# A change to a kernel

A Trainium2 kernel in Tile for eight cores. Each change is traced through the code before it is run; then its result is given, and at the end why.

## The inputs

From the reference program:

~~~python
kernel_name = 'mk_prb_d1_jaxref_r2_9d93a5'
~~~

The reference program's inputs, by name, type and shape, before any split over the cores:

~~~text
L0_attn_x: bfloat16 [2, 4096, 512]
L0_attn_A_ssm: bfloat16 [512, 16]
L0_attn_B_ssm: bfloat16 [512, 16]
L0_attn_C_ssm: bfloat16 [512, 16]
L0_attn_D_ssm: bfloat16 [512]
L0_attn_scale1: bfloat16 [512]
L0_attn_scale2: bfloat16 [512]
L0_attn_w1: bfloat16 [512, 2048]
L0_attn_b1: bfloat16 [2048]
L0_attn_w2: bfloat16 [2048, 512]
L0_attn_b2: bfloat16 [512]
L0_ffn_w_gate: bfloat16 [1408, 512]
L0_ffn_w_up: bfloat16 [1408, 512]
L0_ffn_w_down: bfloat16 [512, 1408]
~~~

## The kernel

This version passes the check below.

~~~python
import ml_dtypes
import numpy as np
import concourse.bass as bass
from concourse import mybir
from concourse.libnrt import (
    PhysicalAddress,
    get_dma_mask_from_physical,
    logical_to_physical_core_id,
)
BF = mybir.dt.bfloat16
F32 = mybir.dt.float32
U16 = mybir.dt.uint16
ALU = mybir.AluOpType
AF = mybir.ActivationFunctionType
AX = mybir.AxisListType.X
ET = mybir.EngineType
ALL = [list(range(8))]
def input_shard_spec():
    all8 = ("core_a", "core_b", "hbm")
    return {
        "L0_attn_x": ("core_a", ("core_b", "hbm"), None),
        "L0_attn_A_ssm": (all8, None),
        "L0_attn_B_ssm": (all8, None),
        "L0_attn_C_ssm": (all8, None),
        "L0_attn_D_ssm": (all8,),
        "L0_attn_scale1": (all8,),
        "L0_ffn_w_gate": ("core_a", ("core_b", "hbm")),
        "L0_ffn_w_up": ("core_a", ("core_b", "hbm")),
        "L0_ffn_w_down": (all8, None),
    }
def _consts():
    eye = np.eye(128, dtype=np.float32)
    mats = np.zeros((128, 128 + 128 + 8 + 512), np.float32)
    mats[:, 0:128] = eye
    mats[:, 128:256] = eye[::-1]
    for p in range(128):
        mats[p, 256 + p // 16] = 1.0
        for m in range(8):
            mats[p, 264 + m * 64:264 + (m + 1) * 64] = 1.0 if m == p // 16 else 0.0
    f = np.zeros((128, 20 + 128 + 129 + 128), np.float32)
    f[:, 0] = -np.arange(128)
    f[:, 2:4] = -1.0 / 512
    f[:, 4:6] = 1.0 / 512
    f[:, 6:8] = 1e-5
    f[:, 8:10] = 1e-6
    f[:, 10:14] = -0.5
    f[:, 14] = -1.0
    f[:, 15] = 1.0
    dt = np.exp(np.linspace(np.log(0.001), np.log(0.1), 16)).astype(np.float32)
    f[:, 20:148] = np.tile(dt, 8)[None]
    f[:, 148:277] = -np.arange(129, dtype=np.float32)[None]
    f[:, 277:405] = eye
    return mats.astype(ml_dtypes.bfloat16), f
def kernel(tc, ins, outs):
    nc = tc.nc
    full = lambda t: t[tuple(slice(None) for _ in t.shape)]
    ins = {k: full(v) for k, v in ins.items()}
    outs = [full(o) for o in outs]
    V, S, G, PE = nc.vector, nc.scalar, nc.gpsimd, nc.tensor
    x_d = ins["L0_attn_x"][0]
    out = outs[0].rearrange("b s d -> (b s) d")
    mats_np, f_np = _consts()
    mats_d = nc.inline_tensor(mats_np)
    f_d = nc.inline_tensor(f_np)
    kr_d = nc.dram_tensor("kr_d", [256, 64], BF)
    land = nc.dram_tensor("land_d", [8, 8, 128, 512], BF)
    from contextlib import ExitStack
    with ExitStack() as es:
        P = es.enter_context(tc.sbuf_pool(name="main", bufs=1))
        ps = es.enter_context(tc.psum_pool(name="ps", bufs=1))
        es.enter_context(tc.manual_schedule(engines={ET.PE, ET.DVE, ET.Activation, ET.Pool, ET.SP}))
        def psum(tag, shape, dt=F32):
            bufs = {"gu": 4, "tp": 2, "mm": 2}[tag]
            return ps.tile(shape, dt, tag=tag, name=tag, bufs=bufs)
        def T(shape, dt=BF, name=None, tag=None, bufs=1):
            return P.tile(shape, dt, name=name, tag=tag or name, bufs=bufs)
        TT, TS = V.tensor_tensor, V.tensor_scalar
        GT = G.tensor_tensor
        act = S.activation
        wraw = T([88, 2, 2, 4, 128], name="wraw", tag="w1")
        for a, k in enumerate(("w_gate", "w_up")):
            (nc.sync, nc.scalar)[a].dma_start(out=wraw[:, :, a], in_=ins[f"L0_ffn_{k}"].rearrange("(u p n) h -> p u n h", u=2, n=4))
        xs = T([128, 8, 512], name="xs")
        xv = x_d.rearrange("(c p) d -> p c d", p=128)
        cm = T([128, mats_np.shape[1]], name="cm")
        cf = T([128, f_np.shape[1]], F32, name="cf")
        nc.sync.dma_start(out=xs[:, 0:2], in_=xv[:, 0:2])
        nc.scalar.dma_start(out=cf[:], in_=f_d[:, :])
        nc.scalar.dma_start(out=cm[:], in_=mats_d[:, :])
        nc.sync.dma_start(out=xs[:, 2:4], in_=xv[:, 2:4])
        nc.sync.dma_start(out=xs[:, 4:8], in_=xv[:, 4:8])
        ident, flip, mask8 = cm[:, 0:128], cm[:, 128:256], cm[:, 256:264]
        maskx = cm[:, 264:776]
        negj = cf[:, 0:1]
        cneg, c512, ceps, ceps6, chalf = (cf[:, 2 * i:2 * i + 2] for i in range(1, 6))
        cm1, c1 = cf[:, 14:15], cf[:, 15:16]
        dtr = cf[:, 20:148]
        iota, idf = cf[:, 148:277], cf[:, 277:405]
        abc = T([8, 3, 128], name="abc")
        for i, k in enumerate("ABC"):
            G.dma_start(out=abc[:, i], in_=ins[f"L0_attn_{k}_ssm"].rearrange("(g m) n -> g (m n)", m=8))
        s1g = T([8, 8], name="s1g")
        G.dma_start(out=s1g[:], in_=ins["L0_attn_scale1"].rearrange("(g m) -> g m", m=8))
        ds = T([1, 2, 64], name="ds")
        G.dma_start(out=ds[:, 0], in_=ins["L0_attn_D_ssm"].unsqueeze(0))
        G.dma_start(out=ds[:, 1], in_=ins["L0_attn_scale1"].unsqueeze(0))
        abrd = T([128, 1024], name="abrd", tag="sc0", bufs=2)
        G.dma_start(out=abrd[:], in_=ins["L0_attn_A_ssm"].rearrange("d n -> (d n)").unsqueeze(0).broadcast_to([128, 1024]))
        wgu_t = T([128, 2, 8, 704], name="wgu", tag="wgu")
        wgu = [wgu_t[:, u] for u in range(2)]
        xnp = T([128, 8, 4, 16, 8], name="xnp")
        xqT = T([128, 4, 1024], name="xqT")
        us = T([128, 8, 8, 64], name="us", tag="us")
        ur = T([128, 8, 512], name="ur", tag="ur")
        vp = T([128, 8, 8, 128], name="vp", tag="big1")
        D0 = T([128, 8, 2, 32], F32, name="D0", tag="hT7")
        kr = T([128, 2, 64], name="kr")
        si = T([128, 8, 2, 32], name="si")
        def scales(amax, np_, n, tag, bufs=1):
            s = T([128, n], name=f"s_{tag}", bufs=bufs)
            r = T([128, n], name=f"r_{tag}", bufs=bufs)
            TS(s[0:np_], amax, 1.0 / 6.0, 1e-12, op0=ALU.mult, op1=ALU.max)
            with nc.allow_low_precision("block scale reciprocal"):
                V.reciprocal(r[0:np_], s[0:np_])
            return s, r
        def round4(xr, m):
            TS(m.bitcast(U16), xr.bitcast(U16), 0x7FFF, None, op0=ALU.bitwise_and)
            TS(m, m, 64.0, 96.0, op0=ALU.mult, op1=ALU.max)
            TT(xr, xr, m, op=ALU.add)
            TT(xr, xr, m, op=ALU.subtract)
        def gather(dst, src):
            with tc.collective(replica_groups=ALL, shared_outs=[dst], sems=1) as cc:
                inc = cc.remote_dma_broadcast_einops(dst, src, remote_sem=cc.sems[0], repeat="R p f -> S p R f")
                cc.wait_inc(cc.sems[0], inc, acquire=[dst])
        def exchange(dst, src):
            with tc.collective(replica_groups=ALL, shared_outs=[dst], sems=1) as cc:
                inc = cc.remote_dma_broadcast_einops(dst, src, remote_sem=cc.sems[0], rearrange="R p S f -> S p R f")
                cc.wait_inc(cc.sems[0], inc, acquire=[dst])
        def w_quant(u):
            raw = wraw[:, u].rearrange("p a n (b j) -> p (a n b) j", j=16)
            wam = T([88, 64], F32, name="wam", bufs=2)
            V.tensor_reduce(wam[:], raw, axis=AX, op=ALU.max, apply_absolute_value=True)
            s, r = scales(wam[:], 88, 64, "w", 2)
            wx = T([88, 1024], name="wx", tag="sc0", bufs=2)
            wm = T([88, 1024], name="wm", tag="sc1", bufs=2)
            wq = T([88, 1024], name="wq", tag="sc2", bufs=2)
            TT(wx[:].rearrange("p (b j) -> p b j", j=16), raw, r[0:88].unsqueeze(2).broadcast_to([88, 64, 16]), op=ALU.mult)
            round4(wx[:], wm[:])
            TT(wq[:].rearrange("p (c j b) -> p c b j", b=8, j=16), wx[:].rearrange("p (c b j) -> p c b j", b=8, j=16), s[0:88].rearrange("p (c b) -> p c b", b=8).unsqueeze(3).broadcast_to([88, 8, 8, 16]), op=ALU.mult)
            return wq
        def w_send(u, wq):
            wT = T([128, 2, 16, 22], name="wT", tag=("hT3", "hT2")[u])
            tp = psum("tp", [128, 2, 4, 88], BF)
            for a in range(2):
                for n in range(4):
                    PE.transpose(tp[:, a, n], wq[:, (a * 4 + n) * 128:(a * 4 + n + 1) * 128], ident[0:88, 0:88])
            for a in range(2):
                S.copy(wT[:, a].rearrange("p (pp n) b -> p n pp b", n=4), tp[:, a].rearrange("p n (b pp) -> p n pp b", pp=4))
            gather(wgu[u], wT[:].rearrange("p a j b -> p (a j b)"))
        nm = T([128, 8], F32, name="nm")
        vs = T([128, 8], F32, name="vs")
        rstd = T([128, 8], F32, name="rstd")
        kk = T([128, 8], F32, name="kk")
        nb = T([128, 8], F32, name="nb")
        def ln_sum(g):
            for c in (2 * g, 2 * g + 1):
                junk = T([128, 512], name="junk", bufs=1)
                act(junk[:], xs[:, c], AF.Identity, scale=-1.0 / 512, accum_out=nm[:, c:c + 1])
        def ln_sq(g):
            for c in (2 * g, 2 * g + 1):
                junk = T([128, 512], name="junk", bufs=1)
                act(junk[:], xs[:, c], AF.Square, bias=nm[:, c:c + 1], accum_out=vs[:, c:c + 1])
            q = slice(2 * g, 2 * g + 2)
            GT(vs[:, q], vs[:, q], c512, op=ALU.mult)
            GT(rstd[:, q], vs[:, q], ceps, op=ALU.add)
            GT(rstd[:, q], rstd[:, q], chalf, op=ALU.pow)
            GT(nb[:, q], nm[:, q], rstd[:, q], op=ALU.mult)
        fks = {}
        def ln_k(g):
            q = slice(2 * g, 2 * g + 2)
            GT(kk[:, q], rstd[:, q], rstd[:, q], op=ALU.mult)
            GT(kk[:, q], kk[:, q], vs[:, q], op=ALU.mult)
            GT(kk[:, q], kk[:, q], ceps6, op=ALU.add)
            GT(kk[:, q], kk[:, q], chalf, op=ALU.pow)
            for c in (2 * g, 2 * g + 1):
                fks[c] = T([128, 128], name="fk", bufs=4)
                GT(fks[c][:], flip, kk[:, c:c + 1].broadcast_to([128, 128]), op=ALU.mult)
        def ln_xn(g):
            for c in (2 * g, 2 * g + 1):
                act(xnp[:, c], xs[:, c].rearrange("p (k b j) -> p k j b", b=8, j=16), AF.Identity, bias=nb[:, c:c + 1], scale=rstd[:, c:c + 1])
        xn_nat = lambda c: xnp[:, c].rearrange("p k j b -> p k b j")
        def flips(g):
            for c in (2 * g, 2 * g + 1):
                fp = psum("mm", [128, 512])
                PE.matmul(fp[:], fks[c][:], xnp[:, c].rearrange("p k j b -> p (k j b)"), start=True, stop=True)
                S.copy(us[:, :, c, :].rearrange("p (k s) (b j) -> p k s b j", s=2, j=16), fp[:].rearrange("p (k j s b) -> p k s b j", k=4, j=16, s=2))
        def x_quant(g):
            cs = slice(2 * g, 2 * g + 2)
            xam = T([128, 64], F32, name="xam", bufs=2)
            V.tensor_reduce(xam[:].rearrange("p (k b) -> p k b", b=8), xnp[:, cs].rearrange("p c k j b -> p (c k) b j"), axis=AX, op=ALU.max, apply_absolute_value=True)
            s, r = scales(xam[:], 128, 64, "x", 2)
            xr = T([128, 1024], name="xr", tag="sc0", bufs=2)
            xm = T([128, 1024], name="xm", tag="sc1", bufs=2)
            xrv = xr[:].rearrange("p (k j b) -> p k j b", j=16, b=8)
            bc = lambda t: t[:].rearrange("p (k b) -> p k b", b=8).unsqueeze(2).broadcast_to([128, 8, 16, 8])
            TT(xrv, xnp[:, cs].rearrange("p c k j b -> p (c k) j b"), bc(r), op=ALU.mult)
            round4(xr[:], xm[:])
            TT(xrv, xrv, bc(s), op=ALU.mult)
            return xr
        def x_tr(g, xr):
            tp = psum("tp", [128, 2, 4, 128], BF)
            for i in range(8):
                PE.transpose(tp[:, i // 4, i % 4], xr[:, i * 128:(i + 1) * 128], ident)
            S.copy(xqT[:, :, g * 256:(g + 1) * 256].rearrange("p k (c t) -> p c k t", c=2), tp[:])
        ea = T([8, 128], F32, name="ea", tag="x1", bufs=4)
        ac = T([8, 2, 128], F32, name="ac")
        om = T([8, 128], F32, name="om")
        rea = T([8, 128], F32, name="rea", tag="x1", bufs=4)
        arow = T([128, 2, 8], F32, name="arow")
        dA128 = T([128, 8], F32, name="dA128")
        mc = T([128, 8, 8], name="mc")
        dsum = T([1, 64], name="dsum")
        ek = T([128, 8, 130], name="ek", tag="hT5")
        abx = T([128, 1024], F32, name="abx", tag="yr")
        toep = T([128, 128, 64], name="toep", tag="big0")
        def par_a():
            act(ea[:], abc[:, 0], AF.Exp)
            GT(ac[:, 0], ea[:], dtr[0:8], op=ALU.mult)
            act(om[:], ac[:, 0], AF.Exp, scale=-1.0)
            act(abx[:], abrd[:], AF.Exp)
            act(rea[:], abc[:, 0], AF.Exp, scale=-1.0)
            GT(om[:], c1[0:8].broadcast_to([8, 128]), om[:], op=ALU.subtract)
            GT(om[:], om[:], rea[:], op=ALU.mult)
            GT(om[:], om[:], abc[:, 1], op=ALU.mult)
            GT(om[:], om[:], abc[:, 2], op=ALU.mult)
            GT(ac[:, 1].rearrange("g (m n) -> g m n", n=16), om[:].rearrange("g (m n) -> g m n", n=16), s1g[:].unsqueeze(2).broadcast_to([8, 8, 16]), op=ALU.mult)
            GT(dsum[:], ds[:, 0], ds[:, 1], op=ALU.mult)
        def par_b():
            arow_p = psum("mm", [128, 2, 8])
            for i in range(2):
                PE.transpose(arow_p[:, i], ac[:, i], idf[0:8, 0:8])
            S.copy(arow[:], arow_p[:])
            act(dA128[:], arow[:, 0], AF.Exp, scale=-128.0)
            GT(mc[:], mask8.unsqueeze(1).broadcast_to([128, 8, 8]), arow[:, 1].unsqueeze(2).broadcast_to([128, 8, 8]), op=ALU.mult)
            for g in range(8):
                act(ek[:, g, 0:129], iota, AF.Exp, scale=arow[:, 0, g:g + 1])
            kp = psum("mm", [128, 64])
            for g in range(8):
                PE.matmul(kp[:, 8 * g:8 * g + 8], ek[:, g, 0:128], mc[:, g], start=(g == 0), stop=False)
                PE.matmul(kp[:, 8 * g:8 * g + 8], ident[0:1, :], dsum[:, 8 * g:8 * g + 8], start=False, stop=(g == 7))
            S.copy(kr[:, 0], kp[:])
            nc.sync.dma_start(out=kr_d[0:127, :], in_=kr[0:127, 1])
            nc.sync.dma_start(out=kr_d[127:255, :], in_=kr[:, 0])
            nc.sync.dma_start(out=toep[:].rearrange("p i m -> p (i m)"), in_=bass.AP(kr_d[:, :].tensor, 0, [[64, 128], [1, 8192]]))
        def par_c():
            av = abx[:].rearrange("p (g q) -> p g q", q=128)
            GT(av, av, dtr.unsqueeze(1).broadcast_to([128, 8, 128]), op=ALU.mult)
            vpa = vp[:]
            vdiag = bass.AP(vpa.tensor, vpa.offset, [list(vpa.ap[0]), [1024, 8], [144, 8], [1, 16]])
            act(vdiag, abx[:].rearrange("p (g m n) -> p g m n", m=8, n=16), AF.Exp, scale=negj)
            G.tensor_copy(D0[:, :, :, 1:32], dA128[:].unsqueeze(2).unsqueeze(3).broadcast_to([128, 8, 2, 31]))
        ucols = ur[:].rearrange("p r (c m) -> p m (r c)", m=64)
        so = T([128, 512], F32, name="so", tag="hT6")
        sm = T([128, 8, 8, 64], name="sm", tag="wd")
        def states():
            zp = psum("mm", [128, 8, 64])
            for g in range(8):
                for m in range(8):
                    PE.matmul(zp[:, g], vp[:, g, m], ucols[:, 8 * g + m], start=(g == 0 and m == 0), stop=(g == 7 and m == 7))
            V.tensor_tensor_scan(so[:], D0[:].rearrange("p a b c -> p (a b c)"), zp[:].rearrange("p a b -> p (a b)"), 0.0, op0=ALU.mult, op1=ALU.add)
            sov = so[:].rearrange("p (g b c) -> p g b c", g=8, b=2)
            for b in range(2):
                TT(si[:, :, b, 1:32], sov[:, :, b, 0:31], arow[:, 1].unsqueeze(2).broadcast_to([128, 8, 31]), op=ALU.mult)
            for g in range(8):
                TT(sm[:, g], si[:, g].rearrange("p b c -> p (b c)").unsqueeze(1).broadcast_to([128, 8, 64]), maskx.rearrange("p (m c) -> p m c", m=8), op=ALU.mult)
        def apply(ys, gs):
            ysv = ys[:].rearrange("p s c m -> p m (s c)")
            for g in gs:
                yp = psum("mm", [128, 8, 64])
                for m in range(8):
                    PE.matmul(yp[:, m], toep[:, :, 8 * g + m], ucols[:, 8 * g + m], start=(m == 0), stop=False)
                PE.matmul(yp[:].rearrange("p m c -> p (m c)"), ek[:, g, 1:129], sm[:, g].rearrange("p m c -> p (m c)"), start=False, stop=True)
                S.copy(ysv[:, 8 * g:8 * g + 8], yp[:])
        def wd_quant():
            dq = []
            for h in range(2):
                raw = wdraw[:, h * 704:(h + 1) * 704].rearrange("p (b j) -> p b j", j=16)
                dam = T([64, 44], F32, name="dam", bufs=2)
                V.tensor_reduce(dam[:], raw, axis=AX, op=ALU.max, apply_absolute_value=True)
                s, r = scales(dam[:], 64, 44, "d", 2)
                dx = T([64, 704], name="dx", tag="sc0", bufs=2)
                dm = T([64, 704], name="dm", tag="sc1", bufs=2)
                dh = T([64, 704], name="dq", tag="sc2", bufs=2)
                TT(dx[:].rearrange("p (b j) -> p b j", j=16), raw, r[0:64].unsqueeze(2).broadcast_to([64, 44, 16]), op=ALU.mult)
                round4(dx[:], dm[:])
                TT(dh[:].rearrange("p (h j b) -> p h b j", h=2, j=16), dx[:].rearrange("p (h b j) -> p h b j", h=2, j=16), s[0:64].rearrange("p (h b) -> p h b", h=2).unsqueeze(3).broadcast_to([64, 2, 22, 16]), op=ALU.mult)
                dq.append(dh)
            return dq
        def wd_send(dq):
            wdT = T([128, 11, 64], name="wdT")
            tp = psum("tp", [128, 11, 64], BF)
            for i in range(11):
                if i == 5:
                    PE.transpose(tp[0:64, 5], dq[0][:, 640:704], ident[0:64, 0:64])
                    PE.transpose(tp[64:128, 5], dq[1][:, 0:64], ident[0:64, 0:64])
                elif i < 5:
                    PE.transpose(tp[:, i], dq[0][:, i * 128:(i + 1) * 128], ident[0:64, 0:64])
                else:
                    PE.transpose(tp[:, i], dq[1][:, i * 128 - 704:i * 128 - 576], ident[0:64, 0:64])
            S.copy(wdT[:], tp[:])
            gather(wd[:], wdT[:].rearrange("p a b -> p (a b)"))
        hs, hTs = {}, {}
        def gate_up(c):
            h = hs[c] = T([128, 1408], name="h", bufs=6)
            for q in range(4):
                half, u = q % 2, q // 2
                gp = psum("gu", [128, 352])
                up = psum("gu", [128, 352])
                for a, pt in enumerate((gp, up)):
                    for k in range(4):
                        PE.matmul(pt[:], xqT[:, k, c * 128:(c + 1) * 128], wgu[u][:, half * 4 + k, a * 352:(a + 1) * 352], start=(k == 0), stop=(k == 3))
                sg = T([128, 352], name="sg", bufs=4)
                act(sg[:], gp[:], AF.Silu)
                ub = T([128, 352], name="ub", bufs=4)
                S.copy(ub[:], up[:])
                qq = half * 2 + u
                TT(h[:, qq * 352:(qq + 1) * 352], sg[:], ub[:], op=ALU.mult)
        def h_quant(c):
            h = hs[c]
            hm = T([128, 1408], name="hm", tag="sc1", bufs=2)
            am = T([128, 88], F32, name="am", bufs=2)
            V.tensor_reduce(am[:], h[:].rearrange("p (q j b) -> p q b j", q=4, j=16), axis=AX, op=ALU.max, apply_absolute_value=True)
            s, r = scales(am[:], 128, 88, "h", bufs=2)
            hv = h[:].rearrange("p (q j b) -> p q j b", q=4, j=16)
            bc = lambda t: t[:].rearrange("p (q b) -> p q b", q=4).unsqueeze(2).broadcast_to([128, 4, 16, 22])
            TT(hv, hv, bc(r), op=ALU.mult)
            round4(h[:], hm[:])
            GT(hv, hv, bc(s), op=ALU.mult)
        def h_tr(c):
            h = hs[c]
            hT = hTs[c] = T([128, 11, 128], name=f"hT{c}")
            for lo, n in ((0, 6), (6, 5)):
                tp = psum("tp", [128, n, 128], BF)
                for i in range(n):
                    PE.transpose(tp[:, i], h[:, (lo + i) * 128:(lo + i + 1) * 128], ident)
                S.copy(hT[:, lo:lo + n], tp[:])
        ss = T([128, 8], F32, name="ss")
        r2 = T([128, 8], F32, name="r2")
        def a_norm(hf):
            x1s, h2s = [], []
            cs = range(4 * hf, 4 * hf + 4)
            for c in cs:
                x1 = T([128, 512], name="x1", bufs=4)
                x1s.append(x1)
                TT(x1[:].rearrange("p (k r b j) -> p k r b j", k=4, r=2, j=16), xnp[:, c].rearrange("p k j (r b) -> p k r b j", r=2), yr[:].rearrange("p (k r) (c b j) -> p c k r b j", r=2, c=8, j=16)[:, c], op=ALU.add)
                junk = T([128, 512], name="junk", bufs=1)
                act(junk[:], x1[:], AF.Square, accum_out=ss[:, c:c + 1])
            sl = slice(4 * hf, 4 * hf + 4)
            GT(r2[:, sl], ss[:, sl], cf[:, 4:5].broadcast_to([128, 4]), op=ALU.mult)
            GT(r2[:, sl], r2[:, sl], cf[:, 8:9].broadcast_to([128, 4]), op=ALU.add)
            GT(r2[:, sl], r2[:, sl], cf[:, 10:14], op=ALU.pow)
            for c, x1 in zip(cs, x1s):
                h2 = T([128, 512], name="h2", tag=("sc0", "sc2")[c % 2], bufs=2)
                h2s.append(h2)
                TS(h2[:], x1[:], r2[:, c:c + 1], None, op0=ALU.mult)
            for k in range(4):
                tp = psum("tp", [128, 4, 128], BF)
                for i in range(4):
                    PE.transpose(tp[:, i], h2s[i][:, k * 128:(k + 1) * 128], ident)
                act(h2T[:, k, hf * 512:(hf + 1) * 512], tp[:].rearrange("p i t -> p (i t)"), AF.Copy, scale=bs[:, 16 + k:17 + k])
            for c, x1 in zip(cs, x1s):
                GT(res[:, c], xs[:, c], b2b[:], op=ALU.add)
                GT(res[:, c], res[:, c], x1[:], op=ALU.add)
        gTs = {}
        def mm1(hf, fs):
            for f in fs:
                pt = psum("mm", [128, 512])
                for k in range(4):
                    PE.matmul(pt[:], w1[:, k, f * 128:(f + 1) * 128], h2T[:, k, hf * 512:(hf + 1) * 512], start=(k == 0), stop=(k == 3))
                act(gTs[hf][:, f], pt[:], AF.Gelu, bias=bs[:, f:f + 1])
        def outp(c, cc):
            pt = psum("mm", [128, 512])
            for f in range(16):
                PE.matmul(pt[:], gTs[c // 4][:, f, (c % 4) * 128:(c % 4 + 1) * 128], w2[:, f], start=(f == 0), stop=False)
            for i in range(11):
                PE.matmul(pt[:], hTs[c][:, i], wd[:].rearrange("p r (i m) -> p i r m", m=64)[:, i], start=False, stop=(i == 10))
            o = T([128, 512], name="o", tag="x1", bufs=4)
            TT(o[:], pt[:], res[:, c], op=ALU.add)
            for arm in tc.SwitchCoreId([ET.Pool, ET.SP], n=128):
                rank = arm.logical % 8
                node = arm.node_id_4 & 1
                phys = lambda k: logical_to_physical_core_id(arm.logical - rank + k, node, trn_type="TRN2")
                if rank:
                    root = phys(0)
                    pa = PhysicalAddress.from_phys(root)
                    cc.remote_dma(land[c, rank], o[:], remote_sem=cc.sems[c], pid=pa.pnc, routing_id=pa.rid, dma_engine_mask=get_dma_mask_from_physical(arm.pa.phys, root))
                else:
                    if c == 0:
                        cc.wait_entry_barrier(synchronizes=[land[:]])
                    tot = sum(bin(get_dma_mask_from_physical(phys(k), arm.pa.phys)).count("1") for k in range(1, 8))
                    cc.wait_inc(cc.sems[c], tot, acquire=[land[c]])
                    nc.sync.dma_start(out=out[c * 128:(c + 1) * 128, :], in_=o[:])
                    ov = out.rearrange("(r c q p) d -> c q r (p d)", r=8, c=8, q=16)[c]
                    nc.sync.dma_start(out=ov[:, 1:8], in_=land[c, 1:8].rearrange("r (q p) d -> q r (p d)", q=16))
        ln_sum(0)
        ln_sum(1)
        ln_sq(0)
        wq0 = w_quant(0)
        ln_sq(1)
        w_send(0, wq0)
        ln_xn(0)
        ln_k(0)
        G.memset(kr[:, 1], 0.0)
        par_a()
        ln_k(1)
        G.memset(D0[:], 0.0)
        G.memset(si[:], 0.0)
        G.memset(vp[:].rearrange("p a b c -> p (a b c)").bitcast(mybir.dt.uint32), 0)
        wq1 = w_quant(1)
        ln_xn(1)
        ln_sum(2)
        ln_sum(3)
        w_send(1, wq1)
        flips(0)
        par_b()
        par_c()
        xr = x_quant(0)
        x_tr(0, xr)
        ln_sq(2)
        ln_sq(3)
        flips(1)
        vec20 = T([20, 128], name="vec20")
        nc.sync.dma_start(out=vec20[0:16, :], in_=ins["L0_attn_b1"].rearrange("(f p) -> f p", p=128))
        nc.sync.dma_start(out=vec20[16:20, :], in_=ins["L0_attn_scale2"].rearrange("(f p) -> f p", p=128))
        b2b = T([128, 512], name="b2b")
        nc.sync.dma_start(out=b2b[:], in_=ins["L0_attn_b2"].unsqueeze(0).broadcast_to([128, 512]))
        wdraw = T([64, 1408], name="wdraw", tag="hT4")
        nc.sync.dma_start(out=wdraw[:], in_=ins["L0_ffn_w_down"])
        w1 = T([128, 4, 2048], name="w1")
        nc.sync.dma_start(out=w1[:], in_=ins["L0_attn_w1"].rearrange("(k p) f -> p k f", p=128))
        bs = T([128, 20], F32, name="bs")
        gate_up(0)
        ln_k(2)
        ln_xn(2)
        flips(2)
        xr = x_quant(1)
        x_tr(1, xr)
        gate_up(1)
        ln_k(3)
        ln_xn(3)
        flips(3)
        exchange(ur[:], us[:].rearrange("p s c m -> p s (c m)"))
        xr = x_quant(2)
        gate_up(2)
        x_tr(2, xr)
        xr = x_quant(3)
        gate_up(3)
        x_tr(3, xr)
        states()
        gate_up(4)
        ys = T([128, 8, 8, 64], name="ys", tag="us")
        apply(ys, range(8))
        yr = T([128, 8, 512], name="yr")
        exchange(yr[:], ys[:].rearrange("p s c m -> p s (c m)"))
        vp20 = psum("tp", [128, 20], BF)
        PE.transpose(vp20[:], vec20[:], ident[0:20, 0:20])
        S.copy(bs[:], vp20[:])
        h_quant(0)
        gate_up(5)
        h_tr(0)
        dq = wd_quant()
        h_quant(1)
        gate_up(6)
        h_tr(1)
        wd = T([128, 8, 704], name="wd")
        wd_send(dq)
        gate_up(7)
        h2T = T([128, 4, 1024], name="h2T", tag="ur")
        res = xs
        w2 = T([128, 16, 512], name="w2", tag="wgu")
        nc.sync.dma_start(out=w2[:], in_=ins["L0_attn_w2"].rearrange("(f p) d -> p f d", p=128))
        gTs[0] = T([128, 16, 512], name="gT0", tag="big0")
        gTs[1] = T([128, 16, 512], name="gT1", tag="big1")
        a_norm(0)
        mm1(0, range(8))
        h_quant(2)
        a_norm(1)
        mm1(0, range(8, 16))
        h_tr(2)
        h_quant(3)
        mm1(1, range(0, 4))
        h_tr(3)
        h_quant(4)
        mm1(1, range(4, 8))
        h_tr(4)
        h_quant(5)
        mm1(1, range(8, 16))
        h_tr(5)
        h_quant(6)
        h_quant(7)
        with tc.collective(replica_groups=ALL, shared_outs=[land[:]], sems=8) as cc:
            outp(0, cc)
            h_tr(6)
            outp(1, cc)
            h_tr(7)
            for c in range(2, 8):
                outp(c, cc)
~~~

## The check

Each version is built for the chip and then run in the instruction-level simulator with its race detector on. The run must end, and the outputs must be finite and agree with the reference within bounds. A version can fail by a data race, a semaphore race, a deadlock, NaN or inf, wrong values, a read of memory that it has not written, or a refusal by the build. The simulator fills memory that was never written with NaN and refuses most reads of bytes that still belong to an earlier tile. Tile gives a tile its slot at its first write; tiles of one tag take their slots in the order in which the code first writes them, while other ready work may be reordered; a deadlock over slots is found when the kernel is built.

## Change 1, to the kernel above

~~~diff
--- before.py
+++ after.py
@@ -111,7 +111,6 @@
         xnp = T([128, 8, 4, 16, 8], name="xnp")
         xqT = T([128, 4, 1024], name="xqT")
         us = T([128, 8, 8, 64], name="us", tag="us")
-        ur = T([128, 8, 512], name="ur", tag="ur")
         vp = T([128, 8, 8, 128], name="vp", tag="big1")
         D0 = T([128, 8, 2, 32], F32, name="D0", tag="hT7")
         kr = T([128, 2, 64], name="kr")
@@ -242,8 +241,9 @@
             S.copy(arow[:], arow_p[:])
             act(dA128[:], arow[:, 0], AF.Exp, scale=-128.0)
             GT(mc[:], mask8.unsqueeze(1).broadcast_to([128, 8, 8]), arow[:, 1].unsqueeze(2).broadcast_to([128, 8, 8]), op=ALU.mult)
-            for g in range(8):
-                act(ek[:, g, 0:129], iota, AF.Exp, scale=arow[:, 0, g:g + 1])
+            prod = T([128, 8, 129], F32, name="prod", tag="ur")
+            GT(prod[:], iota.unsqueeze(1).broadcast_to([128, 8, 129]), arow[:, 0].unsqueeze(2).broadcast_to([128, 8, 129]), op=ALU.mult)
+            act(ek[:, :, 0:129], prod[:], AF.Exp)
             kp = psum("mm", [128, 64])
             for g in range(8):
                 PE.matmul(kp[:, 8 * g:8 * g + 8], ek[:, g, 0:128], mc[:, g], start=(g == 0), stop=False)
@@ -259,7 +259,6 @@
             vdiag = bass.AP(vpa.tensor, vpa.offset, [list(vpa.ap[0]), [1024, 8], [144, 8], [1, 16]])
             act(vdiag, abx[:].rearrange("p (g m n) -> p g m n", m=8, n=16), AF.Exp, scale=negj)
             G.tensor_copy(D0[:, :, :, 1:32], dA128[:].unsqueeze(2).unsqueeze(3).broadcast_to([128, 8, 2, 31]))
-        ucols = ur[:].rearrange("p r (c m) -> p m (r c)", m=64)
         so = T([128, 512], F32, name="so", tag="hT6")
         sm = T([128, 8, 8, 64], name="sm", tag="wd")
         def states():
@@ -310,10 +309,11 @@
             S.copy(wdT[:], tp[:])
             gather(wd[:], wdT[:].rearrange("p a b -> p (a b)"))
         hs, hTs = {}, {}
-        def gate_up(c):
-            h = hs[c] = T([128, 1408], name="h", bufs=6)
-            for q in range(4):
-                half, u = q % 2, q // 2
+        def gate_up(c, u, eng):
+            if c not in hs:
+                hs[c] = T([128, 1408], name="h", bufs=6)
+            h = hs[c]
+            for half in range(2):
                 gp = psum("gu", [128, 352])
                 up = psum("gu", [128, 352])
                 for a, pt in enumerate((gp, up)):
@@ -324,7 +324,7 @@
                 ub = T([128, 352], name="ub", bufs=4)
                 S.copy(ub[:], up[:])
                 qq = half * 2 + u
-                TT(h[:, qq * 352:(qq + 1) * 352], sg[:], ub[:], op=ALU.mult)
+                eng.tensor_tensor(h[:, qq * 352:(qq + 1) * 352], sg[:], ub[:], op=ALU.mult)
         def h_quant(c):
             h = hs[c]
             hm = T([128, 1408], name="hm", tag="sc1", bufs=2)
@@ -412,23 +412,40 @@
         ln_k(0)
         G.memset(kr[:, 1], 0.0)
         par_a()
+        xr0 = x_quant(0)
+        ln_xn(1)
+        x_tr(0, xr0)
+        wq1 = w_quant(1)
         ln_k(1)
+        par_b()
+        gate_up(0, 0, G)
+        w_send(1, wq1)
+        gate_up(1, 0, G)
+        flips(0)
+        flips(1)
         G.memset(D0[:], 0.0)
         G.memset(si[:], 0.0)
         G.memset(vp[:].rearrange("p a b c -> p (a b c)").bitcast(mybir.dt.uint32), 0)
-        wq1 = w_quant(1)
-        ln_xn(1)
+        xr1 = x_quant(1)
         ln_sum(2)
+        x_tr(1, xr1)
+        ln_sq(2)
+        gate_up(2, 0, G)
+        ln_xn(2)
+        ln_k(2)
         ln_sum(3)
-        w_send(1, wq1)
-        flips(0)
-        par_b()
+        ln_sq(3)
+        xr2 = x_quant(2)
+        gate_up(3, 0, G)
+        ln_xn(3)
+        ln_k(3)
         par_c()
-        xr = x_quant(0)
-        x_tr(0, xr)
-        ln_sq(2)
-        ln_sq(3)
-        flips(1)
+        flips(2)
+        flips(3)
+        ur = T([128, 8, 512], name="ur", tag="ur")
+        ucols = ur[:].rearrange("p r (c m) -> p m (r c)", m=64)
+        exchange(ur[:], us[:].rearrange("p s c m -> p s (c m)"))
+        xr3 = x_quant(3)
         vec20 = T([20, 128], name="vec20")
         nc.sync.dma_start(out=vec20[0:16, :], in_=ins["L0_attn_b1"].rearrange("(f p) -> f p", p=128))
         nc.sync.dma_start(out=vec20[16:20, :], in_=ins["L0_attn_scale2"].rearrange("(f p) -> f p", p=128))
@@ -439,65 +456,58 @@
         w1 = T([128, 4, 2048], name="w1")
         nc.sync.dma_start(out=w1[:], in_=ins["L0_attn_w1"].rearrange("(k p) f -> p k f", p=128))
         bs = T([128, 20], F32, name="bs")
-        gate_up(0)
-        ln_k(2)
-        ln_xn(2)
-        flips(2)
-        xr = x_quant(1)
-        x_tr(1, xr)
-        gate_up(1)
-        ln_k(3)
-        ln_xn(3)
-        flips(3)
-        exchange(ur[:], us[:].rearrange("p s c m -> p s (c m)"))
-        xr = x_quant(2)
-        gate_up(2)
-        x_tr(2, xr)
-        xr = x_quant(3)
-        gate_up(3)
-        x_tr(3, xr)
+        gate_up(0, 1, G)
+        gate_up(1, 1, G)
+        x_tr(2, xr2)
+        x_tr(3, xr3)
+        gate_up(2, 1, G)
+        gate_up(3, 1, G)
+        h_quant(0)
         states()
-        gate_up(4)
+        gate_up(4, 0, V)
+        gate_up(4, 1, V)
+        h_tr(0)
         ys = T([128, 8, 8, 64], name="ys", tag="us")
         apply(ys, range(8))
         yr = T([128, 8, 512], name="yr")
         exchange(yr[:], ys[:].rearrange("p s c m -> p s (c m)"))
+        h_quant(1)
         vp20 = psum("tp", [128, 20], BF)
         PE.transpose(vp20[:], vec20[:], ident[0:20, 0:20])
         S.copy(bs[:], vp20[:])
-        h_quant(0)
-        gate_up(5)
-        h_tr(0)
+        gate_up(5, 0, V)
+        gate_up(5, 1, V)
+        h_tr(1)
+        h_quant(2)
+        gate_up(6, 0, V)
+        gate_up(6, 1, V)
+        h2T = T([128, 4, 1024], name="h2T", tag="ur")
+        res = xs
+        h_tr(2)
         dq = wd_quant()
-        h_quant(1)
-        gate_up(6)
-        h_tr(1)
+        gate_up(7, 0, V)
+        a_norm(0)
+        gate_up(7, 1, V)
         wd = T([128, 8, 704], name="wd")
         wd_send(dq)
-        gate_up(7)
-        h2T = T([128, 4, 1024], name="h2T", tag="ur")
-        res = xs
+        h_quant(3)
         w2 = T([128, 16, 512], name="w2", tag="wgu")
         nc.sync.dma_start(out=w2[:], in_=ins["L0_attn_w2"].rearrange("(f p) d -> p f d", p=128))
         gTs[0] = T([128, 16, 512], name="gT0", tag="big0")
         gTs[1] = T([128, 16, 512], name="gT1", tag="big1")
-        a_norm(0)
         mm1(0, range(8))
-        h_quant(2)
         a_norm(1)
         mm1(0, range(8, 16))
-        h_tr(2)
-        h_quant(3)
-        mm1(1, range(0, 4))
         h_tr(3)
         h_quant(4)
-        mm1(1, range(4, 8))
+        mm1(1, range(0, 4))
         h_tr(4)
         h_quant(5)
-        mm1(1, range(8, 16))
+        mm1(1, range(4, 12))
         h_tr(5)
         h_quant(6)
         h_quant(7)
+        mm1(1, range(12, 16))
         with tc.collective(replica_groups=ALL, shared_outs=[land[:]], sems=8) as cc:
             outp(0, cc)
             h_tr(6)
~~~

### Trace

1. Hunks in order.
 - `ur` is no longer created at the top.
 - par_b: `prod` (F32, [128,8,129], tag "ur") is written by Pool. One activation then fills `ek[:, :, 0:129]` in place of eight.
 - `ucols` moves down beside the new `ur`.
 - `gate_up(c, u, eng)`: half the work per call, `h` created on the first call, product on `eng`.
 - Main sequence: x_quant, x_tr, gate_up, flips, exchange, h_quant, a_norm, wd_send and mm1 are reordered. This touches tags sc0, sc1, sc2, h, fk, ur, x1, gu and tp.

2. prod: does it fit, and is it legal? Per partition it is 8*129*4 = 4128 bytes, while `ur` takes 8*512*2 = 8192, so the tag does not grow. Pool reads `iota` (in cf) and `arow`, both F32 in SBUF; PSUM, which the Trainium skill's PSUM page forbids to GpSimd, is not involved. ACT writes columns 0..128 of each 130-wide row of `ek`. The later reads are `ek[:, g, 0:128]` and `ek[:, g, 1:129]`, so every byte read has been written. The product and Exp equal the former scale form.

3. Tag "ur", one slot: its order of first writes is prod, ur, h2T. The last reader of prod is the activation in par_b, before `exchange(ur[:], ...)`. The last readers of ur are the matmuls in `apply`, before a_norm(0) writes h2T. The exchange names ur in `shared_outs`, so the collective owns the destination's readiness. `ucols` is assigned before `states()` is called, so the closures find it. No trouble here.

4. gate_up: which weights and tokens does each trip read? gate_up(0,0) reads `xqT[:, k, 0:128]` and wgu[0]: x_tr(0) wrote columns 0..255 and w_send(0) came earlier. gate_up(3,0) reads 384:512, which x_tr(1) wrote. gate_up(0,1) follows w_send(1). gate_up(4,·) reads 512:640 after x_tr(2), and gate_up(7,·) reads 896:1024 after x_tr(3). `qq = half*2+u` takes 0 and 2 for u=0, then 1 and 3 for u=1, so all four quarters of h are written before h_quant(c). Pool operands `sg`, `ub` and `h` are SBUF.

5. Tag h, six slots: h0..h5 take slots 0..5. h6 needs h0, last read in h_tr(0), before gate_up(6,0). h7 needs h1, and h_tr(1) also comes before. That closes.

6. fk, four slots: chunks 0..3 are written in ln_k(0) and ln_k(1); flips(0) and flips(1) read them before ln_k(2). Chunks 4..7 then fill four free slots, read by flips(2) and flips(3). Closed. LayerNorm order: ln_xn(2) follows ln_sq(2), which gives nb and rstd; the same holds for 1 and 3.

7. sc0, two slots: the sequence is abrd, wx0, xr0, wx1, xr1, xr2, xr3, dx, dx, then h2 for even chunks. abrd is read in par_a before x_quant(0). xr0 is transposed before xr1. xr1 is transposed before xr2. xr2 and xr3 are live together until x_tr(2) and x_tr(3), with no sc0 write between. The two dx tiles finish inside wd_quant, so h2 for c=0 and c=2 can take those slots. sc1 holds only temporaries that end within their own function.

8. sc2, two slots: wq0, wq1, then `dh = T([64, 704], name="dq", tag="sc2", bufs=2)` twice, then h2 for odd c. wq0 and wq1 are read in w_send(0) and w_send(1), long before. The two dq tiles therefore hold both slots once wd_quant has run. Their readers are the transposes of wd_send: `PE.transpose(tp[:, i], dq[0][...])` for i<5, both tiles at i=5, and dq[1] after that.

9. Where does the new order put those readers? The printed order is `dq = wd_quant()`, `gate_up(7, 0, V)`, `a_norm(0)`, `gate_up(7, 1, V)`, then `wd_send(dq)`. Does a_norm(0) need an sc2 slot? `tag=("sc0", "sc2")[c % 2]` with c = 0,1,2,3: c=1 and c=3 take sc2. Both slots are held by dq[0] and dq[1], unread at that point. The earlier order ran wd_send before a_norm(0), so this is new.

10. Can another order rescue it? `tc.manual_schedule` lists PE, DVE, Activation, Pool and SP, so each engine follows the code's order. On DVE, `TS(h2[:], x1[:], r2[:, c:c + 1], ...)` for c=1 waits until dq[0] is released. That release needs the wd_send transposes of dq[0]. On PE these stand after a_norm(0)'s `PE.transpose(tp[:, i], h2s[i][...])`. For k=0, i=1 that transpose reads the h2 of c=1, which DVE has not written. So DVE waits on wd_send at PE, and PE must first pass a transpose that waits on DVE. The cycle is closed whatever the timings, and the slot count cannot break it: c=1 already needs one of two slots, both held.

11. Remaining places. hT2 (wT of u=1, then h_tr(2)), hT4 (wdraw read by wd_quant, then h_tr(4)), hT5 (ek, then h_tr(5)), wd (sm, then the gather after apply) and wgu (w2 after gate_up(7,1)) each reuse a slot after its last reader. bs is written before a_norm(0) reads it, and `yr` is exchanged before. No second fault shows.

12. Weighing: step 10's cycle is certain on every schedule and lies in slot allocation, which is resolved when the kernel is built, before any data moves. The forecast is a deadlock over tag sc2, between dq in wd_send and h2 in a_norm(0).

Verdict before the run: it deadlocks (chance of passing: 3 in 100).

### Result

The version deadlocked.

~~~text
concourse.bass_interp.DeadlockException: Deadlock detected!
Tile w2_1359 (needed by I-1360, InstDMACopy from kernel.py::495) is waiting for a slot of tag 'wgu' of pool 'main' (bufs=1); all of that tag's slots are held by wgu_126.
Tile h2_1258 (needed by I-1259, InstTensorScalarPtr from kernel.py::365) is waiting for a slot of tag 'sc2' of pool 'main' (bufs=2); all of that tag's slots are held by dq_1184, dq_1199.
If the tiles on a line above must be live at the same time, raise bufs= for their tag or give some of them another tag.
Core 0, ins I-1261, InstTensorScalarPtr from kernel.py::365 deadlocked waiting for instruction I-1259, InstTensorScalarPtr from kernel.py::365 to start in instruction I-1261
Core 0, ins I-1263, InstTensorScalarPtr from kernel.py::365 deadlocked waiting for instruction I-1259, InstTensorScalarPtr from kernel.py::365 to start in instruction I-1263
Core 0, ins I-1266, InstMatmult from kernel.py::369 deadlocked waiting for instruction I-1259, InstTensorScalarPtr from kernel.py::365 to complete in instruction I-1266
Core 0, ins I-1267, InstMatmult from kernel.py::369 deadlocked waiting for instruction I-1261, InstTensorScalarPtr from kernel.py::365 to complete in instruction I-1267
Core 0, ins I-1267, InstMatmult from kernel.py::369 deadlocked waiting for instruction I-1266, InstMatmult from kernel.py::369 to start in instruction I-1267
Core 0, ins I-1268, InstMatmult from kernel.py::369 deadlocked waiting for instruction I-1266, InstMatmult from kernel.py::369 to start in instruction I-1268
Core 0, ins I-1269, InstActivation from kernels/kernel.
~~~

## Trying a fix

Steps 8 to 10 found this fault. `h2_1258`, needed by I-1259, waits for tag `sc2`, held by `dq_1184` and `dq_1199`. The `wgu` line for `w2_1359` follows: `gate_up(7, 1, V)` stands behind the cycle. The repair must put `wd_send(dq)` before `a_norm(0)`.

~~~diff
--- before.py
+++ after.py
@@ -487,8 +487,8 @@
         dq = wd_quant()
         gate_up(7, 0, V)
+        wd = T([128, 8, 704], name="wd")
+        wd_send(dq)
         a_norm(0)
         gate_up(7, 1, V)
-        wd = T([128, 8, 704], name="wd")
-        wd_send(dq)
         h_quant(3)
         w2 = T([128, 16, 512], name="w2", tag="wgu")
~~~

Both dq tiles are read before the h2 tiles for c=1 and c=3 ask for their slots, and `w2` then follows the last read of `wgu`. No space is added. The gather into `wd` still comes after `apply`, the last reader of `sm`, and the collectives keep their order. The other tags release their slots to earlier readers. A second fault hidden by the deadlock, such as a race around the earlier gate_up calls, is the remaining risk; a pass is likely. Chance of passing: 86 in 100.

The patched version passed the check.

The run confirms that the build finishes and the check passes; the version was not run on a chip. The patch cures the fault and gives up only the placing of `a_norm(0)` and `gate_up(7, 1, V)` ahead of `wd_send(dq)`. "The repair must put `wd_send(dq)` before `a_norm(0)`" is too strong: by the code, moving `dq = wd_quant()` and `wd_send(dq)` together after `a_norm(0)` also empties `sc2` for its h2 tiles.

## Why change 1 failed

The rule, stated with the check, is that a tile waits for its slot at its first write. With each engine kept in code order, the reader that frees the slot may not stand behind an instruction that needs the new tile.

The first kernel has the same tags and the same two slots. There `wd_send(dq)` comes before `a_norm(0)`, so on PE the transposes that free both slots stand ahead of those that read h2.

On a chip. The build stops while the instructions are being ordered, so no program exists and nothing reaches a chip.

The trace in hindsight. The forecast of a deadlock was right. Steps 8 to 10 decided it and hold for the two slots printed. Step 10's remark that "the slot count cannot break it" holds for the two slots printed: by the code, and leaving space aside, it takes four slots of `sc2` to hold both dq tiles and the h2 of c=1 and c=3 together. Step 10 rested on reading `tc.manual_schedule` as keeping each engine in code order, and the printed waits agree. Step 11 found no second fault; the patched version passed, so none shows in this check, and the message's `wgu` line is no separate fault.

To carry over. When a change brings a call to stand between the producer and the consumer of some tiles, list the tags that call writes and count the slots that the waiting tiles leave free. If these are too few for the tiles the call must hold at once, and the consumer's engine must first run an instruction that needs one of those left without a slot, the order is a deadlock.
